# A change to a kernel

A Trainium2 kernel in Tile. Each change is traced through the code before it is run; then its result is given, and at the end why.

## The kernel

This version passes the check below.

~~~python
from contextlib import ExitStack
import concourse.bass as bass
import concourse.tile as tile
from concourse import mybir
from concourse._compat import with_exitstack
from concourse.ap import dram_disjoint_views
from concourse.masks import make_identity, make_upper_triangular
F32 = mybir.dt.float32
BF16 = mybir.dt.bfloat16
I32 = mybir.dt.int32
AF = mybir.ActivationFunctionType
ALU = mybir.AluOpType
AX = mybir.AxisListType
PSUM = bass.MemoryType.PSUM
DRAM = bass.MemoryType.DRAM
P = 128
CH = 512
LN_EPS = 1e-5
NORM_EPS_SQ = 1e-24
LOWEST = -3.0e38
@with_exitstack
def scan_moe_kernel(
    ctx: ExitStack,
    tc: tile.TileContext,
    x: bass.AP,
    choosers: bass.AP,
    prompt_wT: bass.AP,
    x_proj_wT: bass.AP,
    dt_wT: bass.AP,
    dt_bias: bass.AP,
    a_logs: bass.AP,
    ds_: bass.AP,
    w_up: bass.AP,
    w_down: bass.AP,
    out: bass.AP,
):
    nc = tc.nc
    B, L, D = x.shape
    E = w_up.shape[0]
    K = choosers.shape[2] - E
    NS = prompt_wT.shape[1]
    R = dt_wT.shape[0]
    H = w_down.shape[2] * P // D
    J = L // P
    ND = D // P
    NH = H // P
    NCH = L // CH
    JC = CH // P
    XP = R + 2 * NS
    TS = P
    NT = (2 * B * L - E) // TS + E
    SH = 4
    BJ = B * J
    assert K == E == 8 and R == 32 and L % CH == 0 and H == CH
    NQ = 4
    Q = NS // NQ
    G = P // Q
    assert Q * G == P and G == 32
    cst = ctx.enter_context(tc.tile_pool(name="cst", bufs=1))
    lst = ctx.enter_context(tc.tile_pool(name="lst", bufs=4))
    pre = ctx.enter_context(tc.tile_pool(name="pre", bufs=4))
    prep = ctx.enter_context(tc.tile_pool(name="prep", bufs=2))
    scn = ctx.enter_context(tc.tile_pool(name="scn", bufs=2))
    ffn = ctx.enter_context(tc.tile_pool(name="ffn", bufs=2))
    ps_s = ctx.enter_context(tc.tile_pool(name="ps_s", bufs=1, space=PSUM))
    ps_t = ctx.enter_context(tc.tile_pool(name="ps_t", bufs=2, space=PSUM))
    ps_h = ctx.enter_context(tc.tile_pool(name="ps_h", bufs=1, space=PSUM))
    ps_m = ctx.enter_context(tc.tile_pool(name="ps_m", bufs=2, space=PSUM))
    front = ctx.enter_context(ExitStack())
    tok = front.enter_context(tc.tile_pool(name="tok", bufs=8))
    sml = front.enter_context(tc.tile_pool(name="sml", bufs=1))
    dram = ctx.enter_context(tc.tile_pool(name="dram", bufs=1, space=DRAM))
    w_row = cst.tile([P, NT], I32, name="w_row")
    line_of = [cst.tile([P, J], I32, name=f"line_of{b}") for b in range(B)]
    token_of = cst.tile([P, NT], I32, name="token_of")
    first = [cst.tile([K, NCH], F32, name=f"first{b}") for b in range(B)]
    ROWS = B * L + TS
    xn_d = dram.tile([ROWS, D + SH], F32, name="xn")
    acc_d = dram.tile([ROWS, D], F32, name="acc")
    bc_d = [
        [dram.tile([2 * NS, CH], F32, name=f"bc{b}_{c}") for c in range(NCH)] for b in range(B)
    ]
    traced = nc.cur_bb.bb.instructions
    start_of_order = len(traced)
    KE = K + E
    chosen_by = cst.tile([P, ND, KE], F32, name="chosen_by")
    nc.sync.dma_start(chosen_by, choosers)
    assert KE <= G
    x_rows = [x[b].rearrange("(p j) d -> p j d", j=J) for b in range(B)]
    def load_x(b: int, j0: int, pool=tok):
        xt = pool.tile([P, JC, D + SH], F32, tag="tok", name="xt")
        nc.sync.dma_start(xt[:, :, 0:D], x_rows[b][:, j0 : j0 + JC, :])
        return xt
    xts = [load_x(b, j0) for b in range(B) for j0 in range(0, J, JC)]
    ident = cst.tile([P, P], F32, name="ident")
    make_identity(nc, ident)
    for xt in xts:
        nc.gpsimd.memset(xt[:, :, D:], 0.0)
    before = cst.tile([P, P], F32, name="before")
    make_upper_triangular(nc, before, val=1.0, diag=False)
    ones = cst.tile([P, P], F32, name="ones")
    nc.vector.memset(ones, 1.0)
    mask = cst.tile([P, G], F32, name="mask")
    nc.vector.tensor_reduce(mask, ident.rearrange("p (t n) -> p t n", n=Q), AX.X, ALU.add)
    idx_l = sml.tile([P, BJ, K], F32, name="idx_l")
    nc.gpsimd.iota(
        idx_l, pattern=[[0, BJ], [1, K]], base=-K, channel_multiplier=0,
        allow_small_or_imprecise_dtypes=True,
    )
    BK = B * K
    idx_m = sml.tile([P, BK, J], F32, name="idx_m")
    nc.gpsimd.iota(
        idx_m.rearrange("p (b k) j -> p b k j", b=B), pattern=[[0, B], [1, K], [0, J]], base=-K,
        channel_multiplier=0, allow_small_or_imprecise_dtypes=True,
    )
    keep = sml.tile([P, BK, J], F32, name="keep")
    nc.vector.memset(keep, 1.0)
    nc.vector.memset(keep[:, :, 0:1], 0.0)
    keep2 = sml.tile([P, E, BJ], F32, name="keep2")
    nc.vector.memset(keep2, 1.0)
    nc.vector.memset(keep2[:, :, 0:1], 0.0)
    idx_t = cst.tile([P, NT], F32, name="idx_t")
    nc.gpsimd.iota(
        idx_t, pattern=[[1, NT]], base=0, channel_multiplier=0,
        allow_small_or_imprecise_dtypes=True,
    )
    LC = 8
    idx_p = cst.tile([P, P, LC], BF16, name="idx_p")
    nc.gpsimd.iota(
        idx_p, pattern=[[1, P], [0, LC]], base=0, channel_multiplier=0,
        allow_small_or_imprecise_dtypes=True,
    )
    part_p = cst.tile([P, B], F32, name="part_p")
    nc.gpsimd.iota(
        part_p, pattern=[[P, B]], base=0, channel_multiplier=1, allow_small_or_imprecise_dtypes=True
    )
    part_j = cst.tile([P, J], BF16, name="part_j")
    nc.gpsimd.iota(
        part_j, pattern=[[1, J]], base=1, channel_multiplier=0, allow_small_or_imprecise_dtypes=True
    )
    spare = cst.tile([P, 1], F32, name="spare")
    nc.gpsimd.iota(
        spare, pattern=[[0, 1]], base=B * L + 1, channel_multiplier=1,
        allow_small_or_imprecise_dtypes=True,
    )
    zero = cst.tile([P, D + SH], F32, name="zero")
    nc.vector.memset(zero, 0.0)
    te8 = cst.tile([P, NT], F32, name="te8")
    row_p = cst.tile([P, 1], F32, name="row_p")
    nc.gpsimd.iota(
        row_p, pattern=[[0, 1]], base=0, channel_multiplier=1, allow_small_or_imprecise_dtypes=True
    )
    NW = 3
    w13_sb = [cst.tile([P, 2 * ND * H], F32, name=f"w13_{i}") for i in range(NW - 1)]
    w2_sb = [cst.tile([P, NH * D], F32, name=f"w2_{i}") for i in range(NW - 1)]
    at = cst.tile([K, CH], F32, name="at")
    nc.gpsimd.iota(
        at, pattern=[[1, CH]], base=0, channel_multiplier=0, allow_small_or_imprecise_dtypes=True
    )
    begins = cst.tile([K, NCH], F32, name="begins")
    nc.gpsimd.iota(
        begins, pattern=[[-CH, NCH]], base=0, channel_multiplier=0,
        allow_small_or_imprecise_dtypes=True,
    )
    pwT = cst.tile([P, ND, NS], F32, name="pwT")
    nc.sync.dma_start(pwT, prompt_wT.rearrange("(h p) s -> p h s", p=P))
    xpT = cst.tile([P, ND, XP], F32, name="xpT")
    nc.sync.dma_start(xpT, x_proj_wT.rearrange("(h p) c -> p h c", p=P))
    dtT = cst.tile([R, D], F32, name="dtT")
    nc.sync.dma_start(dtT, dt_wT)
    bias = cst.tile([P, ND], F32, name="bias")
    nc.sync.dma_start(bias, dt_bias)
    dcol = cst.tile([P, ND], F32, name="dcol")
    nc.sync.dma_start(dcol, ds_)
    na = cst.tile([P, ND, NS], F32, name="na")
    nc.sync.dma_start(na, a_logs)
    nc.sync.dma_start(xn_d[B * L :, :], zero)
    nc.sync.dma_start(acc_d[B * L :, :], zero[:, 0:D])
    def rsqrt(r, v, shape):
        guess = sml.tile(shape, I32, tag="rs_g", name="rs_g")
        nc.vector.tensor_scalar(guess, v[:].bitcast(I32), 1, None, ALU.logical_shift_right)
        nc.vector.tensor_scalar(
            r[:].bitcast(I32), guess, -1.0, float(0x5F3759DF), ALU.mult, ALU.add
        )
        t = sml.tile(shape, F32, tag="rs_t", name="rs_t")
        for _ in range(3):
            nc.vector.scalar_tensor_tensor(t, v, -0.5, r, ALU.mult, ALU.mult)
            nc.vector.tensor_mul(t, t, r)
            nc.vector.scalar_tensor_tensor(r, t, 1.5, r, ALU.add, ALU.mult)
    sq = sml.tile([P, ND, K], F32, tag="sq_m", name="sq_m")
    nc.vector.tensor_mul(sq, chosen_by[:, :, 0:K], chosen_by[:, :, 0:K])
    pk = ps_m.tile([P, KE + K], F32, tag="m", name="pk")
    for h in range(ND):
        nc.tensor.matmul(pk[:, 0:KE], lhsT=ones, rhs=chosen_by[:, h, :], start=h == 0, stop=h == ND - 1)
    for h in range(ND):
        nc.tensor.matmul(pk[:, KE:], lhsT=ones, rhs=sq[:, h, :], start=h == 0, stop=h == ND - 1)
    chooser = cst.tile([P, ND, G], F32, name="chooser")
    nc.vector.memset(chooser, 0.0)
    nc.vector.scalar_tensor_tensor(
        chooser[:, :, 0:KE], pk[:, 0:KE].unsqueeze(1).to_broadcast([P, ND, KE]), -1.0 / D, chosen_by, ALU.mult,
        ALU.add,
    )
    m_len = sml.tile([P, K], F32, tag="m_len", name="m_len")
    nc.vector.tensor_scalar_max(m_len, pk[:, KE:], NORM_EPS_SQ)
    m_scale = sml.tile([P, K], F32, tag="m_scale", name="m_scale")
    rsqrt(m_scale, m_len, [P, K])
    def small_weights():
        diag = cst.tile([P, ND, P], F32, name="diag")
        for h in range(ND):
            nc.vector.tensor_scalar(diag[:, h, :], ident, dcol[:, h : h + 1], None, ALU.mult)
        cp = cst.tile([K, XP], F32, name="cp")
        nc.vector.memset(cp, 0.0)
        differ = cst.tile([P, ND, K], F32, name="differ")
        nc.vector.tensor_copy(differ[:, :, 0:1], chosen_by[:, :, 0:1])
        nc.vector.tensor_sub(differ[:, :, 1:], chosen_by[:, :, 1:K], chosen_by[:, :, 0 : K - 1])
        pc = ps_m.tile([K, NS], F32, tag="m", name="pc")
        for h in range(ND):
            nc.tensor.matmul(
                pc, lhsT=differ[:, h, :], rhs=pwT[:, h, :], start=h == 0, stop=h == ND - 1
            )
        nc.vector.tensor_copy(cp[:, R + NS :], pc)
        nc.scalar.activation(na, na, AF.Exp)
        nc.vector.tensor_scalar_mul(na, na, -1.0)
        return diag, cp
    def over(v, last_dim):
        return v.unsqueeze(2).to_broadcast([P, v.shape[1], last_dim])
    def first_of_max(v, m, i):
        n = v.shape[1]
        nc.vector.tensor_reduce(m, v, AX.X, ALU.max)
        c = sml.tile([P, n, K], F32, tag="fm_c", name="fm_c", bufs=2)
        nc.vector.tensor_tensor(c, v, over(m, K), ALU.is_equal)
        nc.vector.tensor_mul(c, c, idx_l[:, 0:n, :])
        nc.vector.tensor_reduce(i, c, AX.X, ALU.min)
    def list_tokens(place, of_batch, width: int, tag: str, factors, between=()):
        n = place.shape[1]
        lo_hi = []
        for what, op, by in (("lo", ALU.bitwise_and, P - 1), ("hi", ALU.logical_shift_right, 7)):
            v = lst.tile([P, n], I32, tag=f"{tag}i", name="v", bufs=1)
            nc.vector.tensor_scalar(v, place, by, None, op)
            f = lst.tile([P, n], BF16, tag=f"{tag}{what}", name="f", bufs=1)
            nc.vector.tensor_copy(f, v)
            lo_hi.append(f)
        lo, hi = lo_hi
        pl = ps_m.tile([P, 2, width], F32, tag="m", name="pl")
        for m in range(n // LC):
            own = slice(m * LC, (m + 1) * LC)
            one, num = factors(width)
            nc.vector.tensor_tensor(
                one, idx_p, lo[:, own].unsqueeze(1).to_broadcast([P, P, LC]), ALU.is_equal
            )
            nc.vector.tensor_tensor(
                num[:, 2], idx_p[:, 0:width, :], hi[:, own].unsqueeze(1).to_broadcast([P, width, LC]),
                ALU.is_equal,
            )
            b = of_batch[m]
            j0 = m * LC % J
            nc.scalar.activation(num[:, 0], num[:, 2], AF.Copy, scale=part_p[:, b : b + 1])
            nc.vector.tensor_mul(
                num[:, 1], num[:, 2],
                part_j[:, j0 : j0 + LC].unsqueeze(1).to_broadcast([P, width, LC]),
            )
            for i in range(LC):
                nc.tensor.matmul(
                    pl, lhsT=one[:, :, i], rhs=num[:, 0:2, :, i],
                    start=m == 0 and i == 0, stop=m == n // LC - 1 and i == LC - 1,
                )
            if m < len(between):
                between[m]()
        by_p = lst.tile([P, width], F32, tag=f"{tag}h", name="by_p", bufs=1)
        nc.vector.tensor_scalar_mul(by_p, pl[:, 0, :], float(J))
        tokens = lst.tile([P, width], F32, tag=f"{tag}t", name="tokens", bufs=1)
        nc.vector.tensor_add(tokens, by_p, pl[:, 1, :])
        return tokens
    def front_factors(width: int):
        one = tok.tile([P, P, LC], BF16, tag="tok", name="one")
        num = tok.tile([P, 3, width, LC], BF16, tag="tok", name="num")
        return one, num
    def late_factors(width: int):
        one = lst.tile([P, P, LC], BF16, tag="one", name="one", bufs=1)
        num = lst.tile([P, 3, width, LC], BF16, tag="num", name="num", bufs=1)
        return one, num
    by_chooser = [ps_h.tile([P, CH], F32, tag=f"h{b}", name="by_chooser") for b in range(B)]
    scores = [ps_s.tile([P, JC, JC, G], F32, tag=f"y{b}", name="scores") for b in range(B)]
    st = sml.tile([P, BJ, 6], F32, tag="st", name="st")
    xTs = {}
    def take_stats(k: int):
        for i in range(JC):
            nc.vector.bn_stats(st[:, k * JC + i, :], xts[k][:, i, 0:D])
    def turn_rows(k: int):
        xTs[k] = prep.tile([P, ND, CH], F32, tag="du" if k % 2 else "dl", name="xT")
        for h in range(ND):
            pool, tag = ((ps_m, "m"), (ps_t, "t"))[h]
            pt = pool.tile([P, JC, P], F32, tag=tag, name="pt_x")
            for i in range(JC):
                nc.tensor.transpose(pt[:, i, :], xts[k][:, i, h * P : (h + 1) * P], ident)
            nc.scalar.copy(xTs[k][:, h, :], pt.rearrange("p i t -> p (i t)"))
    def score(ks):
        for h in range(ND):
            for k in ks:
                b, r0 = k * JC // J, k % (J // JC) * G
                nc.tensor.matmul(
                    by_chooser[b][r0 : r0 + G, :], lhsT=chooser[:, h, :], rhs=xTs[k][:, h, :],
                    start=h == 0, stop=h == ND - 1,
                )
    def turn_scores(b: int):
        scT = scn.tile([P, CH], F32, tag="ht", name="scT", bufs=4)
        nc.scalar.copy(scT, by_chooser[b])
        for i in range(JC):
            nc.tensor.transpose(scores[b][:, :, i, :], scT[:, i * P : (i + 1) * P], ident)
    def of_batch(b: int):
        return scores[b].rearrange("p a i c -> p (a i) c")
    def find_norm():
        nm = sml.tile([P, BJ], F32, tag="nm", name="nm")
        nc.vector.tensor_add(nm, st[:, :, 1], st[:, :, 4])
        nc.vector.tensor_scalar_mul(nm, nm, -0.5)
        df = sml.tile([P, BJ], F32, tag="df", name="df")
        nc.vector.tensor_sub(df, st[:, :, 1], st[:, :, 4])
        nc.vector.tensor_mul(df, df, df)
        ve = sml.tile([P, BJ], F32, tag="ve", name="ve")
        nc.vector.tensor_add(ve, st[:, :, 2], st[:, :, 5])
        nc.vector.scalar_tensor_tensor(df, df, D / 4.0, ve, ALU.mult, ALU.add)
        nc.vector.tensor_scalar(ve, df, 1.0 / D, LN_EPS, ALU.mult, ALU.add)
        rstd = sml.tile([P, BJ], F32, tag="rstd", name="rstd")
        rsqrt(rstd, ve, [P, BJ])
        nr = sml.tile([P, BJ], F32, tag="nr", name="nr")
        nc.vector.tensor_mul(nr, nm, rstd)
        return nm, rstd, nr
    def normalize(k: int, on_act: bool):
        for i in range(JC):
            j = k * JC + i
            row = xts[k][:, i, 0:D]
            if on_act:
                nc.scalar.activation(
                    row, row, AF.Identity, bias=nr[:, j : j + 1], scale=rstd[:, j : j + 1]
                )
            else:
                nc.vector.tensor_scalar(
                    row, row, nm[:, j : j + 1], rstd[:, j : j + 1], ALU.add, ALU.mult
                )
        b, j0 = k * JC // J, k * JC % J
        nc.sync.dma_start(
            xn_d[b * L : (b + 1) * L, :].rearrange("(p j) d -> p j d", j=J)[:, j0 : j0 + JC, :],
            xts[k],
        )
    def sort_tokens():
        sc = sml.tile([P, BJ, K], F32, tag="sc", name="sc")
        for b in range(B):
            nc.vector.tensor_tensor(
                sc[:, b * J : (b + 1) * J, :], of_batch(b)[:, :, 0:K],
                m_scale.unsqueeze(1).to_broadcast([P, J, K]), ALU.mult,
            )
        bm = sml.tile([P, BJ], F32, tag="bm", name="bm")
        bk = sml.tile([P, BJ], F32, tag="bk", name="bk")
        first_of_max(sc, bm, bk)
        oh = sml.tile([P, BK, J], F32, tag="both", name="oh")
        nc.vector.tensor_tensor(
            oh.rearrange("p (b k) j -> p b k j", b=B), idx_m.rearrange("p (b k) j -> p b k j", b=B),
            bk.rearrange("p (b j) -> p b j", b=B).unsqueeze(2).to_broadcast([P, B, K, J]),
            ALU.is_equal,
        )
        cum = sml.tile([P, BK, J], F32, tag="cum2", name="cum")
        nc.vector.tensor_tensor_scan(
            cum.rearrange("p k j -> p (k j)"), keep.rearrange("p k j -> p (k j)"),
            oh.rearrange("p k j -> p (k j)"), 0.0, ALU.mult, ALU.add,
        )
        tot = sml.tile([P, BK], F32, tag="tot", name="tot")
        nc.vector.tensor_copy(tot, cum[:, :, J - 1])
        pn = ps_m.tile([P, 2 * BK + B], F32, tag="m", name="pn")
        nc.tensor.matmul(pn[:, 0:BK], lhsT=before, rhs=tot, start=True, stop=True)
        nc.tensor.matmul(pn[:, BK : 2 * BK], lhsT=ones, rhs=tot, start=True, stop=True)
        for b in range(B):
            nc.tensor.matmul(
                pn[0:K, 2 * BK + b : 2 * BK + b + 1], lhsT=tot[:, b * K : (b + 1) * K],
                rhs=ones[:, 0:1], start=True, stop=True,
            )
        cnt = sml.tile([P, BK], F32, tag="cnt", name="cnt")
        nc.vector.tensor_copy(cnt, pn[:, BK : 2 * BK])
        base = sml.tile([P, BK], F32, tag="base", name="base")
        for b in range(B):
            own = slice(b * K, (b + 1) * K)
            nc.vector.tensor_tensor_scan(
                base[:, own], ones[:, 0:K], cnt[:, own], 0.0, ALU.mult, ALU.add
            )
        nc.vector.tensor_sub(base, base, cnt)
        nc.vector.scalar_tensor_tensor(base, base, -1.0, pn[:, 0:BK], ALU.add, ALU.add)
        cntT = sml.tile([K, B], F32, tag="cntT", name="cntT")
        nc.vector.tensor_copy(cntT, pn[0:K, 2 * BK : 2 * BK + B])
        po = ps_m.tile([K, B], F32, tag="m", name="po")
        nc.tensor.matmul(po, lhsT=before[0:K, 0:K], rhs=cntT, start=True, stop=True)
        fst = sml.tile([K, B], F32, tag="fst", name="fst")
        nc.vector.tensor_copy(fst, po)
        nc.vector.tensor_tensor(cum, cum, over(base, J), ALU.add)
        nc.vector.tensor_mul(cum, cum, oh)
        posf = sml.tile([P, BJ], F32, tag="posf", name="posf")
        nc.vector.tensor_reduce(
            posf.rearrange("p (b j) -> p b j", b=B),
            cum.rearrange("p (b k) j -> p b j k", b=B), AX.X, ALU.add,
        )
        pos = cst.tile([P, BJ], I32, name="pos")
        nc.vector.tensor_copy(pos, posf)
        for b in range(B):
            nc.vector.tensor_scalar(first[b], begins, fst[:, b : b + 1], None, ALU.add)
        return pos
    def list_rows(b: int, pos):
        own = slice(b * J, (b + 1) * J)
        tokens = list_tokens(
            pos[:, own], [b] * (J // LC), J, "s", late_factors
        )
        nc.vector.tensor_scalar(line_of[b], tokens, -1.0, None, ALU.add)
    lg = sml.tile([P, BJ, E], F32, tag="lg", name="lg")
    oh_e = sml.tile([P, 2, BJ, E], F32, tag="oh", name="oh_e")
    best = [sml.tile([P, BJ], F32, tag=f"best{i}", name="best") for i in range(2)]
    which = [sml.tile([P, BJ], F32, tag=f"which{i}", name="which") for i in range(2)]
    both = sml.tile([P, E, BJ], F32, tag="both", name="both")
    def choose(b: int):
        own = slice(b * J, (b + 1) * J)
        for i in range(2):
            first_of_max(
                lg[:, own, :] if i else of_batch(b)[:, :, K:KE], best[i][:, own], which[i][:, own]
            )
            nc.vector.tensor_tensor(
                oh_e[:, i, own, :], idx_l[:, own, :], over(which[i][:, own], E), ALU.is_equal
            )
            if i == 0:
                nc.vector.scalar_tensor_tensor(
                    lg[:, own, :], oh_e[:, 0, own, :], LOWEST, of_batch(b)[:, :, K:KE], ALU.mult,
                    ALU.add,
                )
        nc.vector.tensor_add(
            both[:, :, own].rearrange("p e j -> p j e"), oh_e[:, 0, own, :], oh_e[:, 1, own, :]
        )
    def route():
        oh = oh_e
        (m1, m2), (i1, i2) = best, which
        (m1, m2), (i1, i2) = best, which
        cum = sml.tile([P, E, BJ], F32, tag="cum2", name="cum2")
        nc.vector.tensor_tensor_scan(
            cum.rearrange("p e j -> p (e j)"), keep2.rearrange("p e j -> p (e j)"),
            both.rearrange("p e j -> p (e j)"), 0.0, ALU.mult, ALU.add,
        )
        tot = sml.tile([P, E], F32, tag="tot2", name="tot2")
        nc.vector.tensor_copy(tot, cum[:, :, BJ - 1])
        pn = ps_m.tile([P, 2 * E], F32, tag="m", name="pn2")
        nc.tensor.matmul(pn[:, 0:E], lhsT=before, rhs=tot, start=True, stop=True)
        nc.tensor.matmul(pn[:, E:], lhsT=ones, rhs=tot, start=True, stop=True)
        normalize(n_x - 1, False)
        n_i = sml.tile([P, E], I32, tag="n_i", name="n_i")
        nc.vector.tensor_scalar(n_i, pn[:, E:], float(TS - 1), None, ALU.add)
        nc.vector.tensor_scalar(
            n_i, n_i, TS.bit_length() - 1, None, ALU.logical_shift_right
        )
        nt = sml.tile([P, E], F32, tag="nt", name="nt")
        nc.vector.tensor_copy(nt, n_i)
        end = sml.tile([P, E], F32, tag="end", name="end")
        nc.vector.tensor_tensor_scan(end, ones[:, 0:E], nt, 0.0, ALU.mult, ALU.add)
        base = sml.tile([P, E], F32, tag="base2", name="base2")
        nc.vector.tensor_sub(base, end, nt)
        nc.vector.tensor_scalar(base, base, float(TS), -1.0, ALU.mult, ALU.add)
        nc.vector.tensor_add(base, base, pn[:, 0:E])
        nc.vector.tensor_tensor(cum, cum, over(base, BJ), ALU.add)
        at = sml.tile([P, 2, BJ, E], F32, tag="at", name="at_slot")
        for i in range(2):
            nc.vector.tensor_mul(at[:, i], oh[:, i], cum.rearrange("p e j -> p j e"))
        sf = sml.tile([P, 2, BJ], F32, tag="sf", name="sf")
        nc.vector.tensor_reduce(sf, at, AX.X, ALU.add)
        slot = sml.tile([P, 2 * BJ], I32, tag="slot", name="slot")
        nc.vector.tensor_copy(slot, sf.rearrange("p i j -> p (i j)"))
        def find_weights():
            ge = sml.tile([P, NT, E], F32, tag="ge", name="ge")
            nc.vector.tensor_tensor(
                ge, over(idx_t, E), end.unsqueeze(1).to_broadcast([P, NT, E]), ALU.is_ge
            )
            te = sml.tile([P, NT], F32, tag="te", name="te")
            nc.vector.tensor_reduce(te, ge, AX.X, ALU.add)
            nc.vector.tensor_scalar_min(te, te, float(E - 1))
            nc.vector.tensor_scalar(te8, te, -float(E), None, ALU.add)
            held = sml.tile([P, NT], F32, tag="held", name="held")
            nc.vector.memset(held[:, 0:NW], 0.0)
            nc.vector.tensor_tensor(held[:, NW:], te[:, NW:], te[:, : NT - NW], ALU.is_equal)
            nc.vector.tensor_scalar(held, held, float(E * P), row_p, ALU.mult, ALU.add)
            nc.vector.scalar_tensor_tensor(w_row, te, float(P), held, ALU.mult, ALU.add)
            for t in tiles[: NW - 1]:
                t.load_up()
                t.load_down()
        def find_shares():
            share = sml.tile([P, BJ, SH], F32, tag="share", name="share")
            nc.vector.tensor_copy(share[:, :, 0], i1)
            nc.vector.tensor_copy(share[:, :, 3], i2)
            nc.vector.tensor_sub(m2, m2, m1)
            nc.vector.tensor_mul(m2, m2, rstd)
            nc.scalar.activation(m2, m2, AF.Exp)
            nc.vector.tensor_scalar_add(m1, m2, 1.0)
            nc.vector.reciprocal(m1, m1)
            nc.vector.tensor_mul(share[:, :, 1], m2, m1)
            nc.vector.tensor_sub(share[:, :, 2], m1, share[:, :, 1])
            for b in range(B):
                nc.sync.dma_start(
                    xn_d[b * L : (b + 1) * L, D:].rearrange("(p j) c -> p j c", j=J),
                    share[:, b * J : (b + 1) * J, :],
                )
        tokens = list_tokens(
            slot, [m * LC // J % B for m in range(2 * BJ // LC)], NT, "e", front_factors,
            [lambda: None, find_weights, lambda: None, find_shares],
        )
        none = sml.tile([P, NT], F32, tag="none", name="none")
        nc.vector.tensor_scalar(none, tokens, 0.0, spare, ALU.is_equal, ALU.mult)
        nc.vector.scalar_tensor_tensor(token_of, tokens, -1.0, none, ALU.add, ALU.add)
    def gather_scan(b: int, c: int):
        xs = pre.tile([P, JC, D + SH], F32, tag="tok", name="xs")
        for i in range(JC):
            q = c * JC + i
            nc.gpsimd.indirect_dma_start(
                out=xs[:, i, :], out_offset=None, in_=xn_d,
                in_offset=bass.IndirectOffsetOnAxis(ap=line_of[b][:, q : q + 1], axis=0),
            )
        return xs
    class Piece:
        def __init__(self, b: int, c: int):
            self.b, self.c = b, c
            self.zs, self.ys, self.bts = [None] * NQ, [None] * ND, [None] * NQ
        def gather(self):
            self.xs = gather_scan(self.b, self.c)
        def turn(self, h: int):
            if h == 0:
                self.u = pre.tile([P, ND, CH], F32, tag="tok", name="u")
            pt = ps_m.tile([P, JC, P], F32, tag="m", name="pt_u")
            for i in range(JC):
                nc.tensor.transpose(pt[:, i, :], self.xs[:, i, h * P : (h + 1) * P], ident)
            nc.scalar.copy(self.u[:, h, :], pt.rearrange("p i t -> p (i t)"))
        def find_members(self):
            b, c = self.b, self.c
            self.member = scn.tile([K, CH], F32, tag="member", name="member", bufs=1)
            nc.vector.tensor_scalar(self.member, at, first[b][:, c : c + 1], None, ALU.is_ge)
        def project(self, h: int):
            if h == 0:
                self.px = ps_m.tile([XP, CH], F32, tag="m", name="px")
            nc.tensor.matmul(
                self.px, lhsT=xpT[:, h, :], rhs=self.u[:, h, :], start=h == 0, stop=False
            )
        def end_projection(self):
            nc.tensor.matmul(self.px, lhsT=cp, rhs=self.member, start=False, stop=True)
            self.xd = prep.tile([XP, CH], F32, tag="xd", name="xd")
            nc.scalar.copy(self.xd, self.px)
            nc.sync.dma_start(bc_d[self.b][self.c], self.xd[R:XP, :])
        def load_z(self, q: int):
            z = scn.tile([P, CH // G, G], F32, tag=f"z{q}", name="z", bufs=1)
            rows = bc_d[self.b][self.c][NS + q * Q : NS + (q + 1) * Q, :]
            nc.sync.dma_start(
                z.rearrange("p a t -> p (a t)"),
                rows.unsqueeze(0).to_broadcast([G, Q, CH]),
            )
            self.zs[q] = z
        def mask_z(self, q: int):
            z = self.zs[q]
            nc.vector.tensor_mul(z, z, mask.unsqueeze(1).to_broadcast([P, CH // G, G]))
        def load_b(self, q: int):
            bt = scn.tile([P, Q, CH], F32, tag="b", name="bt")
            nc.sync.dma_start(
                bt, bc_d[self.b][self.c][q * Q : (q + 1) * Q, :].partition_broadcast(P)
            )
            self.bts[q] = bt
        def step_size(self, h: int):
            if h == 0:
                self.e = pre.tile([P, ND, CH], F32, tag="tok", name="e")
                self.r = pre.tile([P, ND, CH], F32, tag="tok", name="r")
            pd = ps_m.tile([P, CH], F32, tag="m", name="pd")
            nc.tensor.matmul(
                pd, lhsT=dtT[:, h * P : (h + 1) * P], rhs=self.xd[0:R, :], start=True, stop=True
            )
            nc.scalar.activation(self.e[:, h, :], pd, AF.Abs, bias=bias[:, h : h + 1])
            nc.scalar.activation(self.r[:, h, :], pd, AF.Relu, bias=bias[:, h : h + 1])
        def decay_of_one(self, h: int):
            if h == 0:
                self.w = scn.tile([P, ND, CH], F32, tag="w", name="w", bufs=1)
            nc.scalar.activation(self.e[:, h, :], self.e[:, h, :], AF.Exp, scale=-1.0)
            nc.scalar.activation(self.w[:, h, :], self.e[:, h, :], AF.Identity, bias=ones[:, 0:1])
        def log(self):
            self.dl = prep.tile([P, ND, CH], F32, tag="dl", name="dl")
            nc.scalar.activation(self.dl, self.w, AF.Ln)
        def series(self, i: int):
            if i == 0:
                nc.vector.scalar_tensor_tensor(
                    self.e, self.w, 1.0, self.e, ALU.subtract, ALU.subtract
                )
            elif i == 1:
                nc.vector.tensor_sub(self.r, self.r, self.e)
            elif i == 2:
                nc.vector.tensor_add(self.dl, self.dl, self.r)
            else:
                self.du = prep.tile([P, ND, CH], F32, tag="du", name="du")
                nc.vector.tensor_mul(self.du, self.dl, self.u)
        def begin(self, h: int):
            y = ps_s.tile([P, JC, P], F32, tag=f"y{h}", name=f"y{h}")
            for i in range(JC):
                nc.tensor.matmul(
                    y[:, i, :], lhsT=self.u[:, h, i * P : (i + 1) * P], rhs=diag[:, h, :],
                    start=i == 0, stop=False, skip_group_check=True,
                )
            self.ys[h] = y
        def take_sums(self, h: int):
            if h == 0:
                self.yt = late.tile([P, JC, D], F32, tag="yt", name="yt", bufs=2)
            nc.scalar.copy(self.yt[:, :, h * P : (h + 1) * P], self.ys[h])
        def add_sums(self, to):
            add_rows(
                to,
                [
                    (line_of[self.b][:, self.c * JC + i : self.c * JC + i + 1], self.yt[:, i, :])
                    for i in range(JC)
                ],
            )
    carry = cst.tile([P, NQ, ND, Q], F32, name="carry")
    class Step:
        def __init__(self, piece: Piece, q: int, h: int):
            self.piece, self.q, self.h = piece, q, h
            self.da, self.bu, self.ht = [None] * Q, [None] * Q, [None] * JC
        def decay(self, i: int):
            n = self.q * Q + i
            self.da[i] = scn.tile([P, CH], F32, tag="da", name="da", bufs=6)
            nc.scalar.activation(
                self.da[i], self.piece.dl[:, self.h, :], AF.Exp, scale=na[:, self.h, n : n + 1]
            )
        def feed(self, i: int):
            self.bu[i] = scn.tile([P, CH], F32, tag="bu", name="bu", bufs=3)
            nc.vector.tensor_mul(
                self.bu[i], self.piece.du[:, self.h, :], self.piece.bts[self.q][:, i, :]
            )
        def scan(self, i: int):
            p, q, h = self.piece, self.q, self.h
            if i == 0:
                self.hs = late.tile([P, CH, Q], F32, tag="hs", name="hs", bufs=3)
            start = carry[:, q, h, i : i + 1] if p.c else 0.0
            nc.vector.tensor_tensor_scan(
                self.hs[:, :, i], self.da[i], self.bu[i], start, ALU.mult, ALU.add
            )
        def keep_last(self):
            if self.piece.c < NCH - 1:
                nc.scalar.copy(carry[:, self.q, self.h, :], self.hs[:, CH - 1, :])
        def turn(self, i: int):
            pt = ps_t.tile([P, P // G, P], F32, tag="t", name="pt_s")
            for j in range(P // G):
                t0 = i * P + j * G
                nc.tensor.transpose(
                    pt[:, j, :], self.hs[:, t0 : t0 + G, :].rearrange("p t n -> p (t n)"), ident
                )
            self.ht[i] = scn.tile([P, P // G, P], F32, tag="ht", name="ht", bufs=4)
            nc.scalar.copy(self.ht[i], pt)
        def contract(self, i: int):
            p, q = self.piece, self.q
            for j in range(P // G):
                nc.tensor.matmul(
                    p.ys[self.h][j * G : (j + 1) * G, i, :],
                    lhsT=p.zs[q][:, i * (P // G) + j, :], rhs=self.ht[i][:, j, :],
                    start=False, stop=q == NQ - 1, skip_group_check=True,
                )
    out_rows = out.rearrange("b l d -> (b l) d")
    after = mybir.DependencyInfo(mybir.DependencyClass.Sync, mybir.DependencyReason.DATA)
    behind = mybir.DependencyInfo(mybir.DependencyClass.NoSync, mybir.DependencyReason.DATA)
    adding = []
    def wait_for_adds(ins):
        for other in adding:
            tc.add_manual_dep(ins, other.name, after, reason="rows added")
    def add_rows(to, parts):
        now = []
        for numbers, rows in parts:
            ins = nc.gpsimd.indirect_dma_start(
                out=to, out_offset=bass.IndirectOffsetOnAxis(ap=numbers, axis=0),
                in_=rows, in_offset=None, compute_op=ALU.add,
            ).ins
            for other in now:
                tc.declare_no_dep(ins, other, reason="different rows")
            wait_for_adds(ins)
            now.append(ins)
        adding[:] = now
    up_rows = w_up.rearrange("e p c -> (e p) c")
    down_rows = w_down.rearrange("e p c -> (e p) c")
    class Tile:
        def __init__(self, t: int):
            self.t = t
        def fetch(self, to, rows):
            nc.gpsimd.indirect_dma_start(
                out=to[self.t % NW], out_offset=None, in_=rows,
                in_offset=bass.IndirectOffsetOnAxis(ap=w_row[:, self.t : self.t + 1], axis=0),
                bounds_check=E * P - 1, oob_is_err=False,
            )
        def load_up(self):
            self.fetch(w13_sb, up_rows)
        def load_down(self):
            self.fetch(w2_sb, down_rows)
        def load_rows(self):
            self.xg = ffn.tile([P, D + SH], F32, tag="xg", name="xg_sb", bufs=4)
            nc.gpsimd.indirect_dma_start(
                out=self.xg, out_offset=None, in_=xn_d,
                in_offset=bass.IndirectOffsetOnAxis(ap=token_of[:, self.t : self.t + 1], axis=0),
            )
        def turn(self):
            xg = self.xg
            pt = ps_m.tile([P, ND, P], F32, tag="m", name="pt_g")
            for h in range(ND):
                nc.tensor.transpose(pt[:, h, :], xg[:, h * P : (h + 1) * P], ident)
            self.xT = ffn.tile([P, ND, TS], F32, tag="xT", name="xT")
            nc.scalar.copy(self.xT, pt)
            self.own = ffn.tile([P, 1], F32, tag="own", name="own", bufs=6)
            nc.vector.scalar_tensor_tensor(
                self.own, xg[:, D : D + 1], te8[:, self.t : self.t + 1], xg[:, D + 2 : D + 3],
                ALU.is_equal, ALU.mult,
            )
        def up(self, i: int):
            wk = w13_sb[self.t % NW][:, i * ND * H : (i + 1) * ND * H].rearrange(
                "p (h f) -> p h f", h=ND
            )
            p = ps_h.tile([P, NH, TS], F32, tag=f"h{i}", name=f"p{i}_ps")
            for f in range(NH):
                for h in range(ND):
                    nc.tensor.matmul(
                        p[:, f, :], lhsT=wk[:, h, f * P : (f + 1) * P], rhs=self.xT[:, h, :],
                        start=h == 0, stop=h == ND - 1,
                    )
            if i == 0:
                self.p1 = p
                self.s = ffn.tile([P, NH, TS], F32, tag="t", name="t_sb")
                nc.scalar.activation(self.s, p, AF.Tanh, scale=0.5)
            else:
                self.p3 = p
        def silu(self):
            nc.vector.scalar_tensor_tensor(self.s, self.s, 1.0, self.p1, ALU.add, ALU.mult)
        def gate(self):
            self.g = ffn.tile([P, NH, TS], F32, tag="g", name="g")
            nc.vector.scalar_tensor_tensor(self.g, self.s, 0.5, self.p3, ALU.mult, ALU.mult)
        def down(self):
            w2 = w2_sb[self.t % NW].rearrange("p (f d) -> p f d", f=NH)
            py = ps_m.tile([P, D], F32, tag="m", name="py")
            for f in range(NH):
                nc.tensor.matmul(
                    py, lhsT=self.g[:, f, :], rhs=w2[:, f, :], start=f == 0, stop=f == NH - 1
                )
            yo = ffn.tile([P, D], F32, tag="yo", name="yo", bufs=3)
            nc.scalar.activation(self.own, self.own, AF.Identity, bias=self.xg[:, D + 1 : D + 2])
            nc.scalar.activation(yo, py, AF.Copy, scale=self.own)
            add_rows(acc_d, [(token_of[:, self.t : self.t + 1], yo)])
    pieces = [Piece(b, c) for b in range(B) for c in range(NCH)]
    tiles = [Tile(t) for t in range(NT)]
    n_x = len(xts)
    acc_rows = [(acc_d[r : r + CH, :], x.rearrange("b l d -> (b l) d")[r : r + CH, :]) for r in range(0, B * L, CH)]
    def begin_sums(k: int):
        nc.sync.dma_start(*acc_rows[k])
    for k in range(n_x):
        take_stats(k)
        turn_rows(k)
        if k % 2 == 0 and k:
            score((k - 2, k - 1))
        if k == n_x // 2:
            turn_scores(0)
        if k < n_x // 2:
            begin_sums(k)
    score((n_x - 2, n_x - 1))
    turn_scores(1)
    nm, rstd, nr = find_norm()
    for k in range(n_x - 1):
        normalize(k, True)
    for b in range(B):
        choose(b)
    for k in range(n_x // 2, n_x):
        begin_sums(k)
    route()
    for t in tiles[:NW]:
        t.load_rows()
    pos = sort_tokens()
    diag, cp = small_weights()
    front.close()
    late = ctx.enter_context(tc.tile_pool(name="late", bufs=1))
    w13_sb.append(late.tile([P, 2 * ND * H], F32, name=f"w13_{NW - 1}"))
    w2_sb.append(late.tile([P, NH * D], F32, name=f"w2_{NW - 1}"))
    tiles[NW - 1].load_up()
    tiles[NW - 1].load_down()
    NSUB = Q
    steps = [Step(p, q, h) for p in pieces for q in range(NQ) for h in range(ND)]
    SP_ = NQ * ND
    later = {}
    now = 0
    def vector_work(t: int):
        for when in sorted(later):
            later[when] = [(u, do) for u, do in later[when] if u > t or do()]
    def part_up(t: int, i: int):
        def do():
            vector_work(t - 1)
            tiles[t].up(i)
            later.setdefault(now + 2, []).append((t, tiles[t].silu if i == 0 else tiles[t].gate))
            if i == 1 and t + NW < NT:
                tiles[t + NW].load_up()
        return do
    def part_down(t: int):
        def do():
            if t + 2 < NT:
                turn_tile(t + 2)
            vector_work(t)
            tiles[t].down()
            if t + NW < NT:
                tiles[t + NW].load_down()
        return do
    def turn_tile(t: int):
        tiles[t].turn()
        if t + NW < NT:
            tiles[t + NW].load_rows()
    jobs = []
    for t in range(NT + 1):
        if t < NT:
            jobs += [part_up(t, 0), part_up(t, 1)]
        if t > 0:
            jobs.append(part_down(t - 1))
    turn_tile(0)
    turn_tile(1)
    p = pieces[0]
    lead = [
        [lambda: list_rows(0, pos)], [p.gather], [], [], [], [lambda: p.turn(0)],
        [lambda: p.turn(1), p.find_members],
        [lambda: p.project(0), lambda: p.project(1), p.end_projection],
        [lambda: p.load_b(0), *(lambda q=q: p.load_z(q) for q in range(NQ)), lambda: p.step_size(0)],
        [lambda: p.decay_of_one(0), lambda: p.step_size(1), lambda: p.decay_of_one(1), p.log, lambda: p.series(0),
         lambda: p.series(1)],
        [lambda: p.series(2), lambda: p.series(3)],
        [lambda: p.begin(0), lambda: p.begin(1)], [lambda: p.mask_z(0)],
    ]
    ahead = len(lead)
    for n, more in enumerate(lead):
        jobs[n]()
        for do in more:
            do()
        now += 1
        for _, do in later.pop(now, []):
            do()
    for i in range(Q):
        steps[0].decay(i)
    steps[0].feed(0)
    given = ahead
    n_places = NSUB * (len(steps) - 4)
    plan = {}
    n_all = NSUB * (len(steps) + 1)
    on_pe, on_dve = [0.0] * n_all, [0.0] * n_all
    def at_place(step: int, place: int, do, pe: float = 0.0, dve: float = 0.0):
        step, place = step + place // NSUB, place % NSUB
        plan.setdefault((step, place), []).append(do)
        on_pe[step * NSUB + place] += pe
        on_dve[step * NSUB + place] += dve
    for n, p in enumerate(pieces):
        s0 = n * SP_
        for q in range(1, NQ):
            at_place(max(s0 + 2 * q - 3, 0), NSUB - 1 if n or q > 1 else 0, lambda p=p, q=q: p.load_b(q))
        if n:
            s1 = s0 - SP_
            at_place(max(s1 - 1, 0), 1 if n > 1 else 0, p.gather)
            for h in range(ND):
                at_place(s1 + 1, 2 + h, lambda p=p, h=h: p.turn(h), 0.5)
                at_place(s1 + 2, 1 + 2 * h, lambda p=p, h=h: p.project(h), 0.95)
                at_place(s1 + 3 + h, 2 - 2 * h, lambda p=p, h=h: p.step_size(h), 1.0)
                at_place(s1, 16 + 2 * h, lambda p=p, h=h: p.decay_of_one(h))
            at_place(s1, 20, p.log)
            for i, place in enumerate((21, 22, 25, 26)):
                at_place(s1, place, lambda p=p, i=i: p.series(i), 0.0, 1.1)
            at_place(s1 + 2, 0, p.find_members, 0.0, 0.5)
            at_place(s1 + 3, 0, p.end_projection, 0.95)
            for q, load, use in ((0, 16, 22), (1, 20, 27), (2, 29, 33), (3, 37, 41)):
                at_place(s1, load, lambda p=p, q=q: p.load_z(q))
                at_place(s1, use, lambda p=p, q=q: p.mask_z(q), 0.0, 0.6)
            at_place(s1 + 5, NSUB - 1, lambda p=p: p.load_b(0))
            at_place(s0, 3, lambda p=p: p.begin(0), 0.9)
            at_place(s0 + 1, 1, lambda p=p: p.begin(1), 0.9)
        s2 = s0 + SP_
        to = acc_d if n + 1 < len(pieces) else out_rows
        at_place(s2, 0, lambda p=p: p.take_sums(0))
        at_place(s2, 3, lambda p=p: p.take_sums(1))
        at_place(s2 + (n + 1 < len(pieces)), 0 if n + 1 < len(pieces) else 3, lambda p=p, to=to: p.add_sums(to))
    at_place(2, 3, lambda: list_rows(1, pos), 2.5, 4.0)
    for q in range(1, NQ):
        at_place(2 * q - 1, 2, lambda q=q: pieces[0].mask_z(q), 0.0, 0.6)
    for n in range(NSUB * len(steps)):
        on_dve[n] += 1.75
        if n >= NSUB:
            on_pe[n] += (0.0, 0.9, 0.9, 1.1)[n % NSUB]
    PART, PART_DVE = 2.05, 0.5
    left = len(jobs) - ahead
    ratio = (sum(on_pe[:n_places]) + left * PART) / (sum(on_dve[:n_places]) + left * PART_DVE)
    pe_now = dve_now = 0.0
    copied = False
    for k in range(len(steps) + 1):
        step = steps[k] if k < len(steps) else None
        before_ = steps[k - 1] if k else None
        for i in range(NSUB):
            if step:
                if i + 1 < NSUB:
                    step.feed(i + 1)
                elif k + 1 < len(steps):
                    steps[k + 1].feed(0)
                step.scan(i)
                if k + 1 < len(steps):
                    steps[k + 1].decay(i)
            if before_:
                if i == 0:
                    before_.keep_last()
                elif i < 3:
                    before_.turn(2 * i - 2)
                    before_.turn(2 * i - 1)
                else:
                    for n in range(JC):
                        before_.contract(n)
            for do in plan.pop((k, i), []):
                do()
            place = k * NSUB + i
            pe_now += on_pe[place]
            dve_now += on_dve[place]
            while given < len(jobs) and (
                pe_now + PART / 2 < ratio * dve_now or place >= n_places
            ):
                jobs[given]()
                given += 1
                pe_now += PART
                dve_now += PART_DVE
            for _, do in later.pop(now, []):
                do()
            now += 1
            if given == len(jobs) and not copied:
                copied = True
                for r0 in range(0, B * L, L):
                    wait_for_adds(
                        nc.sync.dma_start(out_rows[r0 : r0 + L, :], acc_d[r0 : r0 + L, :]).ins
                    )
    assert not plan and not later and copied
    order = {}
    for ins in traced[start_of_order:]:
        if ins.engine in order:
            tc.add_manual_dep(ins, order[ins.engine].name, behind, reason="in the order of the text")
        order[ins.engine] = ins
def kernel(
    L0_attn_x, L0_attn_means, L0_attn_prompt_weight, L0_attn_x_proj_weight,
    L0_attn_dt_projs_weight, L0_attn_dt_projs_bias, L0_attn_A_logs, L0_attn_Ds,
    L0_ffn_w_gate, L0_ffn_w1, L0_ffn_w3, L0_ffn_w2,
):
    import numpy as np
    import concourse.bacc as bacc
    from concourse.bass_utils import run_bass_kernel_spmd
    def columns(v):
        v = np.asarray(v)
        return v.reshape(-1, P, *v.shape[1:]).swapaxes(0, 1)
    def rows(w):
        w = np.asarray(w)
        return w.reshape(w.shape[0], -1, P, w.shape[2]).swapaxes(1, 2).reshape(w.shape[0], P, -1)
    ins = {
        "x": L0_attn_x,
        "choosers": columns(np.concatenate([np.asarray(L0_attn_means).T, np.asarray(L0_ffn_w_gate)], axis=1)),
        "prompt_wT": np.asarray(L0_attn_prompt_weight).T,
        "x_proj_wT": np.asarray(L0_attn_x_proj_weight).T,
        "dt_wT": np.asarray(L0_attn_dt_projs_weight).T,
        "dt_bias": columns(L0_attn_dt_projs_bias),
        "a_logs": columns(L0_attn_A_logs),
        "ds": columns(L0_attn_Ds),
        "w_up": np.concatenate([rows(L0_ffn_w1), rows(L0_ffn_w3)], axis=2),
        "w_down": rows(L0_ffn_w2),
    }
    ins = {f"in_{k}_dram": np.ascontiguousarray(v) for k, v in ins.items()}
    nc = bacc.Bacc("TRN2", target_bir_lowering=False, num_devices=1)
    args = [
        nc.dram_tensor(k, v.shape, mybir.dt.from_np(v.dtype), kind="ExternalInput").ap()
        for k, v in ins.items()
    ]
    shape = ins["in_x_dram"].shape
    args.append(nc.dram_tensor("out_0_dram", shape, F32, kind="ExternalOutput").ap())
    with tile.TileContext(nc) as tc:
        scan_moe_kernel(tc, *args)
    r = run_bass_kernel_spmd(nc, [ins], core_ids=[0])
    return r.results[0]["out_0_dram"]
~~~

## The check

Each version is built for the chip and then run in the instruction-level simulator with its race detector on. The run must end, and the outputs must be finite and agree with the reference within bounds. A version can fail by a data race, a semaphore race, a deadlock, NaN or inf, wrong values, a read of memory that it has not written, or a refusal by the build. The simulator fills memory that was never written with NaN and refuses most reads of bytes that still belong to an earlier tile. Tile gives a tile its slot at its first write; tiles of one tag take their slots in the order in which the code first writes them, while other ready work may be reordered; a deadlock over slots is found when the kernel is built. The race detector takes semaphore waits and drains, with what follows from them, as order. Queue order serves between TensorE's matmuls and transposes, except in the row-tile case below; on another engine it does not order a compute instruction's write after an earlier compute instruction's read, whatever the distance. It also counts as data races, when nothing orders them, two engines on one PSUM bank and 32-partition quadrant, reads included; two matmuls from different row tiles of one tiling mode into one bank and quadrant; and two Pool instructions in which different Q7 cores both read or both write the same 16 partitions, the cores being counted from each operand's start partition. A wait on an engine's compute instruction covers its earlier compute instructions. Most reads of SBUF or PSUM bytes last written under another tensor's name are refused, padding included.

## Change 1, to the kernel above

~~~diff
--- before.py
+++ after.py
@@ -50,6 +50,7 @@
     TS = P
     NT = (2 * B * L - E) // TS + E
     SH = 4
+    HC = CH // 2
     BJ = B * J
     assert K == E == 8 and R == 32 and L % CH == 0 and H == CH
     NQ = 4
@@ -166,8 +167,9 @@
     nc.sync.dma_start(pwT, prompt_wT.rearrange("(h p) s -> p h s", p=P))
     xpT = cst.tile([P, ND, XP], F32, name="xpT")
     nc.sync.dma_start(xpT, x_proj_wT.rearrange("(h p) c -> p h c", p=P))
-    dtT = cst.tile([R, D], F32, name="dtT")
-    nc.sync.dma_start(dtT, dt_wT)
+    dtT = cst.tile([XP + R, D], F32, name="dtT")
+    for t in range(2):
+        nc.sync.dma_start(dtT[t * XP : t * XP + R, :], dt_wT)
     bias = cst.tile([P, ND], F32, name="bias")
     nc.sync.dma_start(bias, dt_bias)
     dcol = cst.tile([P, ND], F32, name="dcol")
@@ -533,15 +535,25 @@
             nc.vector.tensor_scalar(self.member, at, first[b][:, c : c + 1], None, ALU.is_ge)
         def project(self, h: int):
             if h == 0:
-                self.px = ps_m.tile([XP, CH], F32, tag="m", name="px")
-            nc.tensor.matmul(
-                self.px, lhsT=xpT[:, h, :], rhs=self.u[:, h, :], start=h == 0, stop=False
-            )
+                self.px = ps_m.tile([2 * XP, HC], F32, tag="m", name="px")
+            for t in range(2):
+                nc.tensor.matmul(
+                    self.px[t * XP : (t + 1) * XP, :], lhsT=xpT[:, h, :],
+                    rhs=self.u[:, h, t * HC : (t + 1) * HC], start=h == 0, stop=False,
+                )
         def end_projection(self):
-            nc.tensor.matmul(self.px, lhsT=cp, rhs=self.member, start=False, stop=True)
-            self.xd = prep.tile([XP, CH], F32, tag="xd", name="xd")
+            for t in range(2):
+                nc.tensor.matmul(
+                    self.px[t * XP : (t + 1) * XP, :], lhsT=cp,
+                    rhs=self.member[:, t * HC : (t + 1) * HC], start=False, stop=True,
+                )
+            self.xd = prep.tile([2 * XP, HC], F32, tag="xd", name="xd")
             nc.scalar.copy(self.xd, self.px)
-            nc.sync.dma_start(bc_d[self.b][self.c], self.xd[R:XP, :])
+            for t in range(2):
+                nc.sync.dma_start(
+                    bc_d[self.b][self.c][:, t * HC : (t + 1) * HC],
+                    self.xd[t * XP + R : (t + 1) * XP, :],
+                )
         def load_z(self, q: int):
             z = scn.tile([P, CH // G, G], F32, tag=f"z{q}", name="z", bufs=1)
             rows = bc_d[self.b][self.c][NS + q * Q : NS + (q + 1) * Q, :]
@@ -559,16 +571,22 @@
                 bt, bc_d[self.b][self.c][q * Q : (q + 1) * Q, :].partition_broadcast(P)
             )
             self.bts[q] = bt
+        def size_products(self):
+            self.pd = [ps_m.tile([P, ND, HC], F32, tag="m", name="pd") for _ in range(2)]
+            for h in range(ND):
+                for t in range(2):
+                    nc.tensor.matmul(
+                        self.pd[t][:, h, :], lhsT=dtT[t * XP : t * XP + R, h * P : (h + 1) * P],
+                        rhs=self.xd[t * XP : t * XP + R, :], start=True, stop=True,
+                    )
         def step_size(self, h: int):
             if h == 0:
                 self.e = pre.tile([P, ND, CH], F32, tag="tok", name="e")
                 self.r = pre.tile([P, ND, CH], F32, tag="tok", name="r")
-            pd = ps_m.tile([P, CH], F32, tag="m", name="pd")
-            nc.tensor.matmul(
-                pd, lhsT=dtT[:, h * P : (h + 1) * P], rhs=self.xd[0:R, :], start=True, stop=True
-            )
-            nc.scalar.activation(self.e[:, h, :], pd, AF.Abs, bias=bias[:, h : h + 1])
-            nc.scalar.activation(self.r[:, h, :], pd, AF.Relu, bias=bias[:, h : h + 1])
+            for t in range(2):
+                own = slice(t * HC, (t + 1) * HC)
+                for to, f in ((self.e, AF.Abs), (self.r, AF.Relu)):
+                    nc.scalar.activation(to[:, h, own], self.pd[t][:, h, :], f, bias=bias[:, h : h + 1])
         def decay_of_one(self, h: int):
             if h == 0:
                 self.w = scn.tile([P, ND, CH], F32, tag="w", name="w", bufs=1)
@@ -815,8 +833,8 @@
         [lambda: list_rows(0, pos)], [p.gather], [], [], [], [lambda: p.turn(0)],
         [lambda: p.turn(1), p.find_members],
         [lambda: p.project(0), lambda: p.project(1), p.end_projection],
-        [lambda: p.load_b(0), *(lambda q=q: p.load_z(q) for q in range(NQ)), lambda: p.step_size(0)],
-        [lambda: p.decay_of_one(0), lambda: p.step_size(1), lambda: p.decay_of_one(1), p.log, lambda: p.series(0),
+        [lambda: p.load_b(0), *(lambda q=q: p.load_z(q) for q in range(NQ)), p.size_products, lambda: p.step_size(0), lambda: p.step_size(1)],
+        [lambda: p.decay_of_one(0), lambda: p.decay_of_one(1), p.log, lambda: p.series(0),
          lambda: p.series(1)],
         [lambda: p.series(2), lambda: p.series(3)],
         [lambda: p.begin(0), lambda: p.begin(1)], [lambda: p.mask_z(0)],
@@ -849,16 +867,17 @@
         if n:
             s1 = s0 - SP_
             at_place(max(s1 - 1, 0), 1 if n > 1 else 0, p.gather)
+            at_place(s1 + 3, 2, p.size_products, 1.1)
             for h in range(ND):
                 at_place(s1 + 1, 2 + h, lambda p=p, h=h: p.turn(h), 0.5)
-                at_place(s1 + 2, 1 + 2 * h, lambda p=p, h=h: p.project(h), 0.95)
-                at_place(s1 + 3 + h, 2 - 2 * h, lambda p=p, h=h: p.step_size(h), 1.0)
+                at_place(s1 + 2, 1 + 2 * h, lambda p=p, h=h: p.project(h), 0.55)
+                at_place(s1 + 3, 2, lambda p=p, h=h: p.step_size(h))
                 at_place(s1, 16 + 2 * h, lambda p=p, h=h: p.decay_of_one(h))
             at_place(s1, 20, p.log)
             for i, place in enumerate((21, 22, 25, 26)):
                 at_place(s1, place, lambda p=p, i=i: p.series(i), 0.0, 1.1)
             at_place(s1 + 2, 0, p.find_members, 0.0, 0.5)
-            at_place(s1 + 3, 0, p.end_projection, 0.95)
+            at_place(s1 + 3, 0, p.end_projection, 0.55)
             for q, load, use in ((0, 16, 22), (1, 20, 27), (2, 29, 33), (3, 37, 41)):
                 at_place(s1, load, lambda p=p, q=q: p.load_z(q))
                 at_place(s1, use, lambda p=p, q=q: p.mask_z(q), 0.0, 0.6)
~~~

### Trace

1. The hunks, in order.
- `HC = CH // 2` = 256.
- `dtT` grows to `[XP + R, D]`, with two loads of `dt_wT` at partitions `t * XP`.
- `project` and `end_projection`: `px` (tag "m") and `xd` (tag "xd") become `[2 * XP, HC]`; each matmul is split in two; two DMAs fill `bc_d`.
- New `size_products`: two `pd` tiles `[P, ND, HC]`, tag "m", four matmuls. `step_size` now only reads `self.pd[t]`.
- `lead`: `size_products` and both `step_size` calls sit in one entry.
- `plan`: `size_products` and both `step_size` calls go to `(s1 + 3, 2)`; PE weights change.

2. Sizes. `turn_rows` indexes a two-entry tuple by `h`, and the plan calls `begin(0)` and `begin(1)`, so ND = 2 and D = 256. NS is not printed. The schedule fixes Q: `scores` has shape `[P, JC, JC, G]` and the places run to `NSUB - 1` with `elif i < 3 ... else` contracting once per step, so Q = 4. Then G = 128/4 = 32, which meets the assert. NS = 16 and XP = 32 + 32 = 64. So `px` is `[128, 256]`, `dtT` is `[96, 256]` and `xd` is `[128, 256]`, all within 128 partitions.

3. Is `dtT` read where it was not written? The loads write partitions 0–31 and 64–95. `size_products` reads `dtT[t * XP : t * XP + R, ...]`, which is 0–31 and 64–95. Partitions 32–63 stay unwritten and no line reads them. The per-partition size is unchanged at 1 KiB.

4. The `px` matmuls. With t = 0 the output is partitions 0–63 and with t = 1 partitions 64–127, each 256 fp32 = 1 KiB of one bank. Operands `xpT[:, h, :]` and `u` start at partition 0 with K = 128, M = 64, so the two are column tiles 0 and 64 of the same row tile. The Trainium skill, "PSUM — Partial Sum Buffer", states that different column tiles may write disjoint partitions of one bank together, that a first matmul clears written-bits only on the quadrants it writes, and that groups in different quadrants of a bank are independent.

5. Accumulation by hand. h = 0, t = 0: `start=True` clears quadrants 0–1 and writes. h = 0, t = 1: `start=True` clears quadrants 2–3 only, so the first group's bits survive. h = 1: both add. `end_projection` adds `cp` (K = 8, partitions 0–7) against `member[:, t * HC : (t + 1) * HC]` with `stop=True`; both start at row 0. Every partition of `px` is written before `nc.scalar.copy(self.xd, self.px)` reads all of it.

6. Is another row tile writing the `px` bank? Every writer of `px` starts at row 0. The slot's next user waits for the release of `px`, which follows the scalar copy, a semaphore wait that covers the earlier matmuls.

7. The `bc_d` stores. t = 0 reads `xd[32:64, :]` into columns 0–255; t = 1 reads `xd[96:128, :]` into columns 256–511. Each is 32 = 2·NS rows by 256 columns. The rows are projection outputs R..XP for tokens `t * 256 ...`, as before. Together they cover `bc_d[b][c]`; `load_b` and `load_z` read the same DRAM tile later in the text, and Tile tracks both writers.

8. The `pd` matmuls, in issue order: (h0, t0), (h0, t1), (h1, t0), (h1, t1). t = 0 has both operands at partitions 0–31, row tile 0; t = 1 has both at 64–95, row tile 64. The Trainium skill, "TensorE: Matmul & The Clock Gate", requires the tile's row to match where both operands start, at 0, 32, 64 or 96, which holds. Can the two row tiles meet in one bank? `self.pd = [ps_m.tile(...) for _ in range(2)]` gives each its own tile of 2·256·4 = 2048 bytes, a full bank, and both are live together, so they occupy the two "m" slots. Row tile 0 writes only `pd[0]`, row tile 64 only `pd[1]`.

9. The second `start=True` into `pd[t]` (h = 1) clears the bank's bits but leaves the h = 0 data, and nothing accumulates onto it. Each output is 256 columns inside one bank.

10. Can an earlier or later matmul from another row tile share a `pd` bank unordered? One `pd` tile takes the slot `px` held, the other the slot of the "m" tile before or after it. In each case the old tile ends with a ScalarE or VectorE read (`copy(self.xd, ...)`, `copy(self.xT, pt)`, `activation(yo, py, ...)`), so the new first write waits on a semaphore behind those reads. The next "m" tile likewise waits for the `step_size` activations, which waited on the `pd` matmuls.

11. ScalarE against TensorE on one bank. `step_size(0)` reads `pd[t][:, 0, :]` while (h1, t) writes the other half of that bank. All four matmuls are traced before any activation, and Tile tracks PSUM dependencies by bank within a tile, so the h = 0 read waits for the h = 1 write too. Both readers (Abs, Relu) are ScalarE, so no second engine reads the bank.

12. Slots: can holding both "m" slots deadlock? `ps_m` has `bufs=2`. In `lead`, entry 8 runs `jobs[8]`, then `size_products`, `step_size(0)`, `step_size(1)` with no "m" allocation between them. In the plan, `at_place(s1 + 3, 2, p.size_products)` is appended before the loop over `h`, so the list at that key begins with `size_products`, `step_size(0)`, `step_size(1)`. `px` lives from `(s1+2, 1)` to `(s1+3, 0)`, so its last read precedes `size_products` in the text. Job tiles `pt_g` and `py` are read within their own job. `list_rows(1, pos)` at `(2, 3)` opens and closes `pl` in one call. Every earlier "m" tile therefore has its readers earlier in the text than the `pd` writes.

13. The `pre` pool, tag "tok", 4 slots: `xs`, `u`, `e`, `r` per piece. `e` and `r` are still created at `(s1 + 3, 2)`, and `e` is written first (Abs before Relu). Piece n's `u` must outlast `begin(1)` at `(s0 + 1, 1)`; its `e` takes the previous `r` slot, last read in `series(2)` a piece earlier. Only the h = 1 half moves earlier, and it needs no slot.

14. Values. `e[:, h, own]` gets tokens `t * 256 ...` from `pd[t][:, h, :]`, which is `dtT` columns for h times the R rows of half t, with `bias[:, h]`. The four (h, t) pairs cover `e` and `r` fully before `decay_of_one(0)` at place 16, which is `(s1 + 4, 0)`, and before lead entry 9. The new PE weights only shift jobs; `vector_work` keeps their order.

15. Forecast. No fault follows from the printed lines. The riskiest new access is the pair of matmuls from row tiles 0 and 64 in `size_products`, closed by the line that allocates a separate `pd` tile per `t`. A smaller risk is the handling of two open groups in `px` without `skip_group_check`, whose rule is not printed; `score` does open groups on disjoint quadrants. The version is expected to pass.

Verdict before the run: it passes the check (chance of passing: 80 in 100).

### Result

The version passed the check.

## Why change 1 passed

A near version failed with a data race:

~~~text
PsumBankConflict: PSUM bank conflict (core 0): PE WRITE(pd_1024) and the earlier PE WRITE(pd_1024) both use PSUM bank 6, partitions 0-31, and nothing orders them: the earlier instruction is PE instruction #348 and engine PE is only synchronized with PE instructions through #339. PSUM collision: two Tensor Engine matmuls from different row tiles (stationary operands at SBUF partitions 0 and 64, tiling mode 32x128) write the same PSUM bank quadrant (partitions 0-127 and 0-127) without ordering. The PE array runs different row tiles of one tiling mode concurrently; on trn2 this is NRT error 1004 (PSUM_COLLISION) at 4 or more fp32 columns per matmul and silently wrong sums at 1-2 columns.
[cut]
~~~

From that version to this one:

~~~diff
--- before.py
+++ after.py
@@ -573,18 +573,19 @@
             self.bts[q] = bt
         def size_products(self):
-            self.pd = [ps_m.tile([P, CH], F32, tag="m", name="pd") for _ in range(ND)]
-            for h, t in ((0, 0), (1, 1), (0, 1), (1, 0)):
-                nc.tensor.matmul(
-                    self.pd[h][:, t * HC : (t + 1) * HC],
-                    lhsT=dtT[t * XP : t * XP + R, h * P : (h + 1) * P],
-                    rhs=self.xd[t * XP : t * XP + R, :], start=True, stop=True, skip_group_check=True,
-                )
+            self.pd = [ps_m.tile([P, ND, HC], F32, tag="m", name="pd") for _ in range(2)]
+            for h in range(ND):
+                for t in range(2):
+                    nc.tensor.matmul(
+                        self.pd[t][:, h, :], lhsT=dtT[t * XP : t * XP + R, h * P : (h + 1) * P],
+                        rhs=self.xd[t * XP : t * XP + R, :], start=True, stop=True,
+                    )
         def step_size(self, h: int):
             if h == 0:
                 self.e = pre.tile([P, ND, CH], F32, tag="tok", name="e")
                 self.r = pre.tile([P, ND, CH], F32, tag="tok", name="r")
-            pd = self.pd[h]
-            nc.scalar.activation(self.e[:, h, :], pd, AF.Abs, bias=bias[:, h : h + 1])
-            nc.scalar.activation(self.r[:, h, :], pd, AF.Relu, bias=bias[:, h : h + 1])
+            for t in range(2):
+                own = slice(t * HC, (t + 1) * HC)
+                for to, f in ((self.e, AF.Abs), (self.r, AF.Relu)):
+                    nc.scalar.activation(to[:, h, own], self.pd[t][:, h, :], f, bias=bias[:, h : h + 1])
         def decay_of_one(self, h: int):
             if h == 0:
~~~

The risk lies in `size_products`. With XP = 64 and R = 32, the t = 0 matmuls take `dtT` and `xd` from partitions 0–31 and the t = 1 matmuls from 64–95. These are two row tiles of one tiling mode, and each writes all 128 output partitions.

The Trainium skill, "PSUM — Partial Sum Buffer", states that different row tiles may not access one bank at the same time and that software must order them. The check counts such a pair as a data race, and queue order does not cover it.

The line that keeps it right is `self.pd = [ps_m.tile([P, ND, HC], F32, tag="m", name="pd") for _ in range(2)]`, written as `self.pd[t][:, h, :]`. Each row tile owns one tile of 2·256·4 = 2048 bytes, a whole bank.

The near version indexed by h instead: `self.pd[h][:, t * HC : (t + 1) * HC]`. Its order (0,0), (1,1), (0,1), (1,0) puts rows 0 and 64 into `pd[0]` with one matmul between them and no semaphore. The message names one `pd_1024` on both sides, with stationary operands at partitions 0 and 64, mode 32x128, bank 6. The pair is likely (0,0) and (0,1). Disjoint columns did not help, because the rule goes by bank and quadrant. Message and skill page agree. The chip: not run.

The trace in hindsight. Step 8 decided it: one `pd` tile, one full bank, per row tile. Step 2 rested on an inference, since D and NS are not printed; the near version's message, with stationary operands at partitions 0 and 64, confirms XP = 64. R = 32 needs no confirming, since the kernel asserts `R == 32`, and its `assert Q * G == P and G == 32` fixes Q = 4 directly. Step 11 rested on Tile tracking PSUM by bank within a tile, which the kernel's lines do not show; the clean race check agrees with it. The result settles the doubt of step 15: the version passed with two open groups in `px` on disjoint quadrants without `skip_group_check`. It also settles the slot questions of steps 12 and 13 for this build.

To carry over. When a change splits a small-K matmul across operand start partitions such as 0 and 64, check that the PSUM tile is indexed by the row tile, so that each row tile writes its own bank; disjoint columns of one bank and TensorE queue order do not separate them.
